# A change to a kernel

A Trainium2 kernel in Tile for eight cores. Each change is traced through the code before it is run; then its result is given, and at the end why.

## The reference

~~~python
import numpy as np
import jax
import jax.numpy as jnp
def _softmax(x, axis=-1):
    return jax.nn.softmax(x, axis=axis)
def _gelu(x):
    return jax.nn.gelu(x, approximate=True)
def _silu(x):
    return jax.nn.silu(x)
def _sigmoid(x):
    return jax.nn.sigmoid(x)
def _layernorm(x, axis=-1, eps=1e-05):
    m = jnp.mean(x, axis=axis, keepdims=True)
    v = jnp.var(x, axis=axis, keepdims=True)
    return (x - m) / jnp.sqrt(v + eps)
def _scatter_add(tgt, idx, src, axis=0):
    return tgt.at[idx].add(src)
def _segment_sum(src, seg, n):
    return jax.ops.segment_sum(src, seg, n)
kernel_name = 'mk_recurrent_d1_jaxref_r8_319757'
def setup_float32(seed: int=0):
    np.random.seed(seed)
    _w = jnp.asarray
    def _L0_attn_setup():
        import jax, jax.numpy as jnp
        import numpy as np
        D_MODEL = 128
        N_SCALES = 2
        R_MIN, R_MAX = (0.9, 0.999)
        TH_MIN, TH_MAX = (0.01, 1.0)
        B, S, D_IN = (4, 512, 128)
        D_PER = D_MODEL // N_SCALES
        def _scan_op(q_i, q_j):
            a_i, b_i = q_i
            a_j, b_j = q_j
            return (a_i * a_j, a_j * b_i + b_j)
        key = jax.random.key(0)
        ks = jax.random.split(key, 16)
        scale = 1.0 / np.sqrt(D_IN)
        inp = {'x': jax.random.normal(ks[0], (B, S, D_IN), jnp.float32)}
        k = 1
        for i in range(N_SCALES):
            inp[f'W_re{i}'] = jax.random.normal(ks[k], (D_IN, D_PER), jnp.float32) * scale
            k += 1
            inp[f'b_re{i}'] = jnp.zeros((D_PER,), jnp.float32)
            inp[f'W_im{i}'] = jax.random.normal(ks[k], (D_IN, D_PER), jnp.float32) * scale
            k += 1
            inp[f'b_im{i}'] = jnp.zeros((D_PER,), jnp.float32)
        inp['W_gate'] = jax.random.normal(ks[k], (D_MODEL, D_MODEL), jnp.float32) * (1.0 / np.sqrt(D_MODEL))
        inp['b_gate'] = jnp.zeros((D_MODEL,), jnp.float32)
        return inp
    _L0_attn_in = _L0_attn_setup()
    def _L0_ffn_setup():
        import jax, jax.numpy as jnp
        import numpy as np
        B, T, D = (1, 128, 128)
        E, S, H = (8, 2, 512)
        key = jax.random.key(0)
        kx, kg, k1, k2, k3 = jax.random.split(key, 5)
        X = jax.random.normal(kx, (B, T, D), jnp.float32)
        Wg = jax.random.normal(kg, (D, E), jnp.float32) * 0.02
        bg = jnp.zeros((E,), jnp.float32)
        W1 = jax.random.normal(k1, (E, D, H), jnp.float32) * 0.02
        W3 = jax.random.normal(k3, (E, D, H), jnp.float32) * 0.02
        W2 = jax.random.normal(k2, (E, H, D), jnp.float32) * 0.02
        return {'X': X, 'Wg': Wg, 'bg': bg, 'W1': W1, 'W2': W2, 'W3': W3}
    _L0_ffn_in = _L0_ffn_setup()
    _d = {'L0_attn_x': _L0_attn_in['x'], 'L0_attn_W_re0': _L0_attn_in['W_re0'], 'L0_attn_b_re0': _L0_attn_in['b_re0'], 'L0_attn_W_im0': _L0_attn_in['W_im0'], 'L0_attn_b_im0': _L0_attn_in['b_im0'], 'L0_attn_W_re1': _L0_attn_in['W_re1'], 'L0_attn_b_re1': _L0_attn_in['b_re1'], 'L0_attn_W_im1': _L0_attn_in['W_im1'], 'L0_attn_b_im1': _L0_attn_in['b_im1'], 'L0_attn_W_gate': _L0_attn_in['W_gate'], 'L0_attn_b_gate': _L0_attn_in['b_gate'], 'L0_ffn_Wg': _L0_ffn_in['Wg'], 'L0_ffn_bg': _L0_ffn_in['bg'], 'L0_ffn_W1': _L0_ffn_in['W1'], 'L0_ffn_W2': _L0_ffn_in['W2'], 'L0_ffn_W3': _L0_ffn_in['W3']}
    _x0 = _d['L0_attn_x']
    _d['L0_attn_x'] = jax.random.normal(jax.random.fold_in(jax.random.key(0), 1), (16, 256, 128), dtype=_x0.dtype)
    del _x0
    return _d
def reference_float32(L0_attn_x, L0_attn_W_re0, L0_attn_b_re0, L0_attn_W_im0, L0_attn_b_im0, L0_attn_W_re1, L0_attn_b_re1, L0_attn_W_im1, L0_attn_b_im1, L0_attn_W_gate, L0_attn_b_gate, L0_ffn_Wg, L0_ffn_bg, L0_ffn_W1, L0_ffn_W2, L0_ffn_W3):
    def _L0_attn_ref(x, W_re0, b_re0, W_im0, b_im0, W_re1, b_re1, W_im1, b_im1, W_gate, b_gate):
        import jax, jax.numpy as jnp
        import numpy as np
        D_MODEL = 128
        N_SCALES = 2
        R_MIN, R_MAX = (0.9, 0.999)
        TH_MIN, TH_MAX = (0.01, 1.0)
        B, S, D_IN = (4, 512, 128)
        D_PER = D_MODEL // N_SCALES
        def _scan_op(q_i, q_j):
            a_i, b_i = q_i
            a_j, b_j = q_j
            return (a_i * a_j, a_j * b_i + b_j)
        r_vals = np.linspace(R_MAX, R_MIN, N_SCALES)
        th_vals = np.linspace(TH_MIN, TH_MAX, N_SCALES)
        Ws = [(W_re0, b_re0, W_im0, b_im0), (W_re1, b_re1, W_im1, b_im1)]
        h_scales = []
        for i in range(N_SCALES):
            r = float(r_vals[i])
            theta = float(th_vals[i])
            a_c = np.complex64(r * np.exp(1j * theta))
            W_re, b_re, W_im, b_im = Ws[i]
            b = (x @ W_re + b_re + 1j * (x @ W_im + b_im)).astype(jnp.complex64) * (1.0 - r)
            a = jnp.full(b.shape, a_c, dtype=jnp.complex64)
            _, h = jax.lax.associative_scan(_scan_op, (a, b), axis=1)
            h_scales.append(h.real)
        h = jnp.concatenate(h_scales, axis=-1)
        gate = jax.nn.sigmoid(h @ W_gate + b_gate)
        return gate * h
    def _L0_ffn_ref(X, Wg, bg, W1, W2, W3):
        import jax, jax.numpy as jnp
        import numpy as np
        B, T, D = (1, 128, 128)
        E, S, H = (8, 2, 512)
        logits = jnp.einsum('btd,de->bte', X, Wg) + bg
        topv, topi = jax.lax.top_k(logits, S)
        w = jax.nn.softmax(topv, axis=-1)
        xs = X[:, :, None, :] * w[..., None]
        out = X
        for e in range(E):
            h = jax.nn.silu(jnp.einsum('btsd,dh->btsh', xs, W1[e])) * jnp.einsum('btsd,dh->btsh', xs, W3[e])
            y = jnp.einsum('btsh,hd->btsd', h, W2[e])
            mask = (topi == e)[..., None]
            out = out + jnp.where(mask, y, 0.0).sum(axis=2)
        return out
    x = L0_attn_x
    xn = _layernorm(x, axis=-1)
    s = _L0_attn_ref(xn, L0_attn_W_re0, L0_attn_b_re0, L0_attn_W_im0, L0_attn_b_im0, L0_attn_W_re1, L0_attn_b_re1, L0_attn_W_im1, L0_attn_b_im1, L0_attn_W_gate, L0_attn_b_gate)
    g = _silu(_L0_ffn_ref(xn, L0_ffn_Wg, L0_ffn_bg, L0_ffn_W1, L0_ffn_W2, L0_ffn_W3))
    x = x + s * g
    return x
_drawn_inputs = setup_float32
def setup_float32(seed=0):
    import zlib
    import numpy as np
    out = dict(_drawn_inputs(seed))
    spreads = {'L0_attn_b_re0': (0.0, 0.8),
     'L0_attn_b_im0': (0.0, 0.8),
     'L0_attn_b_re1': (0.0, 0.8),
     'L0_attn_b_im1': (0.0, 0.8),
     'L0_attn_b_gate': (0.0, 0.8),
     'L0_ffn_bg': (0.0, 0.8)}
    factors = {'L0_attn_W_re0': 8.0,
     'L0_attn_W_im0': 8.0,
     'L0_attn_W_gate': 8.0,
     'L0_ffn_Wg': 8.0,
     'L0_ffn_W1': 8.0,
     'L0_ffn_W2': 8.0,
     'L0_ffn_W3': 8.0}
    for name, (base, spread) in spreads.items():
        noise = np.random.default_rng([zlib.crc32(name.encode()), seed]).standard_normal(out[name].shape)
        drawn = base * np.exp(spread * noise) if base else spread * noise
        out[name] = jnp.asarray(drawn.astype(out[name].dtype))
    for name, factor in factors.items():
        out[name] = (out[name] * factor).astype(out[name].dtype)
    return out
def setup_inputs():
    return {k: jnp.asarray(v).astype(jnp.bfloat16) for k, v in setup_float32(0).items()}
def reference(**inputs):
    out = reference_float32(**{k: v.astype(jnp.float32) for k, v in inputs.items()})
    return jax.tree.map(lambda v: v.astype(jnp.bfloat16), out)
~~~

## The kernel

This version passes the check below.

~~~python
import ml_dtypes
import numpy as np
from concourse import bass, mybir
from concourse.libnrt import (
    PhysicalAddress,
    get_dma_mask_from_physical,
    logical_to_physical_core_id,
)
AF = mybir.ActivationFunctionType
OP = mybir.AluOpType
AX = mybir.AxisListType
BF = mybir.dt.bfloat16
F32 = mybir.dt.float32
I32 = mybir.dt.int32
ET = mybir.EngineType
E, D, H = 8, 128, 512
R_SC = (0.999, 0.9)
TH_SC = (0.01, 1.0)
def input_shard_spec():
    return {"L0_attn_x": (("core_a", "core_b", "hbm"), None, None)}
def _small_consts():
    eye = np.eye(128)
    cen = eye - 1.0 / 128
    return np.concatenate([eye, 0.5 * eye, cen], 1).astype(ml_dtypes.bfloat16)
def _scan_consts():
    p = np.arange(128)
    out = np.zeros((128, 4, 3, 128))
    for s in range(2):
        r, th = R_SC[s], TH_SC[s]
        for i, d in enumerate((-1, 0, 1)):
            k = 2 * (p[None, :] - p[:, None]) + d
            mag = np.where(k >= 0, 0.5 * (1 - r) * r ** np.maximum(k, 0), 0.0)
            out[:, 2 * s, i] = mag * np.cos(th * k)
            out[:, 2 * s + 1, i] = -mag * np.sin(th * k)
    return out.reshape(128, -1).astype(ml_dtypes.bfloat16)
def kernel(tc, ins, outs):
    nc = tc.nc
    out = outs[0]
    P = "L0_attn_"
    x = ins[P + "x"]
    cs_d = nc.inline_tensor(_small_consts(), name="k_small")
    tt_d = nc.inline_tensor(_scan_consts(), name="k_scan")
    pe, act, dve, pool, sp = nc.tensor, nc.scalar, nc.vector, nc.gpsimd, nc.sync
    with (
        tc.sbuf_pool(name="sb", bufs=1) as sb,
        tc.sbuf_pool(name="wk", bufs=3) as wk,
        tc.psum_pool(name="psa", bufs=2) as psA,
        tc.psum_pool(name="psb", bufs=3) as psB,
        tc.psum_pool(name="psm", bufs=1) as psM,
        tc.psum_pool(name="pso", bufs=2) as psO,
    ):
        recv = [sb.tile([128, 8, 256], BF, name=f"recv{h}") for h in range(2)]
        for h in range(2):
            pool.memset(recv[h][:], 0.0)
        with tc.collective(
            replica_groups=[list(range(8))], shared_outs=[r[:] for r in recv], sems=2
        ) as cc:
            x_sb = sb.tile([128, 4, 128], BF, name="x_sb")
            sp.dma_start(
                out=x_sb[:].rearrange("p (b c) d -> p b (c d)", c=2),
                in_=x.rearrange("b (p c) d -> p b (c d)", c=2),
            )
            cs = sb.tile([128, 384], BF, name="cs")
            act.dma_start(out=cs[:], in_=cs_d[:, :])
            eye, heye, cen = cs[:, 0:128], cs[:, 128:256], cs[:, 256:384]
            wg = sb.tile([128, E], BF, name="wg")
            sp.dma_start(out=wg[:], in_=ins["L0_ffn_Wg"][:, :])
            bg = sb.tile([128, E], BF, name="bg")
            pool.dma_start(out=bg[:], in_=ins["L0_ffn_bg"][:].partition_broadcast(128))
            wb = sb.tile([128, 4, 64], BF, name="wb")
            bb = sb.tile([1, 4, 64], BF, name="bb")
            for i, nm in enumerate(("re0", "im0", "re1", "im1")):
                act.dma_start(out=wb[:, i, :], in_=ins[P + "W_" + nm][:, :])
                pool.dma_start(out=bb[:, i, :], in_=ins[P + "b_" + nm][:].unsqueeze(0))
            w1 = sb.tile([128, E, H], BF, name="w1")
            w3 = sb.tile([128, E, H], BF, name="w3")
            w2 = sb.tile([128, E, 4, D], BF, name="w2")
            W1, W3 = (ins["L0_ffn_" + k].rearrange("e d h -> d e h") for k in ("W1", "W3"))
            W2 = ins["L0_ffn_W2"].rearrange("e (p j) d -> p e j d", j=4)
            tt = sb.tile([128, 4, 384], BF, name="tt")
            def load_w(lo, hi):
                sl = slice(lo, hi)
                sp.dma_start(out=w1[:, sl], in_=W1[:, sl])
                sp.dma_start(out=w3[:, sl], in_=W3[:, sl])
                sp.dma_start(out=w2[:, sl], in_=W2[:, sl])
            load_w(0, 1)
            sp.dma_start(out=tt[:].rearrange("p a b -> p (a b)"), in_=tt_d[:, :])
            wgate = sb.tile([128, 128], BF, name="wgate")
            sp.dma_start(out=wgate[:], in_=ins[P + "W_gate"][:, :])
            bgate = sb.tile([128, 1], BF, name="bgate")
            pool.dma_start(out=bgate[:], in_=ins[P + "b_gate"][:].unsqueeze(1))
            load_w(1, 2)
            load_w(2, 4)
            load_w(4, 6)
            load_w(6, 8)
            ones = sb.tile([1, 128], BF, name="ones")
            dve.memset(ones[:], 1.0)
            tie = sb.tile([128, 4, E], I32, name="tie")
            pool.iota(tie[:], [[0, 4], [-1, E]], base=7, channel_multiplier=0)
            ps_xt = psA.tile([128, 512], BF, name="ps_xt", tag="A")
            for c in range(4):
                pe.transpose(ps_xt[:, c * 128:(c + 1) * 128], x_sb[:, c, :], eye)
            xt = sb.tile([128, 512], BF, name="xt")
            act.copy(xt[:], ps_xt[:])
            ps_wg = psB.tile([128, E], F32, name="ps_wg", tag="B")
            pe.matmul(ps_wg[:], cen, wg[:])
            wghl = sb.tile([128, 2, E], BF, name="wghl")
            dve.tensor_copy(wghl[:, 0, :], ps_wg[:])
            dve.tensor_tensor(wghl[:, 1, :], ps_wg[:], wghl[:, 0, :], OP.subtract)
            ps_l = psM.tile([128, 4, E], F32, name="ps_l", tag="M")
            for c in range(4):
                for k in range(2):
                    pe.matmul(ps_l[:, c, :], xt[:, c * 128:(c + 1) * 128], wghl[:, k, :],
                              start=(k == 0), stop=(k == 1))
            st = sb.tile([128, 4, 6], F32, name="st")
            mv = sb.tile([128, 4, 2], F32, name="mv")
            for c in range(4):
                dve.bn_stats(st[:, c, :], x_sb[:, c, :])
            for c in range(4):
                dve.bn_aggr(mv[:, c, :], st[:, c, :])
            rstd = sb.tile([128, 4, 1], F32, name="rstd")
            eps = sb.tile([128, 1], F32, name="eps")
            dve.memset(eps[:], 1e-5)
            sd = sb.tile([128, 4, 1], F32, name="sd")
            act.activation(sd[:], mv[:, :, 1:2], AF.Sqrt, bias=eps[:])
            dve.reciprocal(rstd[:], sd[:])
            xn = sb.tile([128, 4, 128], BF, name="xn")
            for c in range(4):
                dve.tensor_scalar(xn[:, c, :], x_sb[:, c, :], mv[:, c, 0:1], rstd[:, c, :],
                                  OP.subtract, OP.mult)
            l0 = sb.tile([128, 4, E], F32, name="l0")
            dve.tensor_tensor(l0[:], ps_l[:], rstd[:].to_broadcast([128, 4, E]), OP.mult)
            l1 = sb.tile([128, 4, E], F32, name="l1")
            dve.tensor_tensor(l1[:], l0[:], bg[:].unsqueeze(1).to_broadcast([128, 4, E]), OP.add)
            lg = sb.tile([128, 4, E], F32, name="lg")
            dve.scalar_tensor_tensor(lg[:].bitcast(I32), l1[:].bitcast(I32), -8, tie[:],
                                     OP.bitwise_and, OP.bitwise_or)
            m8 = sb.tile([128, 4, 8], F32, name="m8")
            for c in range(4):
                dve.max(m8[:, c, :], lg[:, c, :])
            sm = sb.tile([128, 4, 1], F32, name="sm")
            dve.tensor_tensor(sm[:], m8[:, :, 0:1], m8[:, :, 1:2], OP.add)
            u = sb.tile([128, 4, E], F32, name="u")
            dve.scalar_tensor_tensor(u[:], lg[:], 2.0, sm[:].to_broadcast([128, 4, E]),
                                     OP.mult, OP.subtract)
            th = sb.tile([128, 4, E], F32, name="th")
            act.activation(th[:], u[:], AF.Tanh, scale=0.5)
            mk = sb.tile([128, 4, E], F32, name="mk")
            dve.tensor_tensor(mk[:], lg[:], m8[:, :, 1:2].to_broadcast([128, 4, E]), OP.is_ge)
            wt = sb.tile([128, 4, E], BF, name="wt")
            dve.scalar_tensor_tensor(wt[:], th[:], 1.0, mk[:], OP.add, OP.mult)
            ps_xn = psA.tile([128, 512], BF, name="ps_xn", tag="A")
            for c in range(4):
                pe.transpose(ps_xn[:, c * 128:(c + 1) * 128], xn[:, c, :], eye)
            xnt = sb.tile([128, 512], BF, name="xnt")
            act.copy(xnt[:], ps_xn[:])
            xs = [sb.tile([128, 512], BF, name=f"xs{e}") for e in range(E)]
            def make_xs(e):
                ps_w = psM.tile([128, 512], F32, name="ps_w", tag="M")
                for c in range(4):
                    pe.matmul(ps_w[:, c * 128:(c + 1) * 128],
                              wt[:, c, e:e + 1].to_broadcast([128, 128]), heye)
                if e < 2:
                    dve.tensor_tensor(xs[e][:], ps_w[:], xnt[:], OP.mult)
                else:
                    wbc = wk.tile([128, 512], BF, name="wbc")
                    act.copy(wbc[:], ps_w[:])
                    pool.tensor_tensor(xs[e][:], wbc[:], xnt[:], OP.mult)
            make_xs(0)
            ps_b = [psB.tile([128, 2, 256], F32, name="ps_b", tag="B") for _ in range(2)]
            bt = sb.tile([128, 4, 256], BF, name="bt")
            for c in range(4):
                pb = ps_b[c // 2][:, c % 2, :]
                pe.matmul(pb, xnt[:, c * 128:(c + 1) * 128], wb[:].rearrange("p a b -> p (a b)"),
                          start=True, stop=False)
                pe.matmul(pb, ones[:], bb[:].rearrange("p a b -> p (a b)"), start=False, stop=True)
            for i in range(2):
                act.copy(bt[:, 2 * i:2 * i + 2, :], ps_b[i][:])
            ps_h = psB.tile([128, 512], F32, name="ps_h", tag="B")
            for b in range(2):
                for s in range(2):
                    o = ps_h[s * 64:(s + 1) * 64, b * 256:(b + 1) * 256]
                    n = 0
                    for ri in range(2):
                        k = 2 * s + ri
                        for c in range(2):
                            pe.matmul(o, bt[:, 2 * b + c, k * 64:(k + 1) * 64],
                                      tt[:, k, (1 - c) * 128:(1 - c) * 128 + 256],
                                      start=(n == 0), stop=(n == 3))
                            n += 1
            h2 = sb.tile([128, 512], BF, name="h2")
            act.copy(h2[:], ps_h[:])
            ps_g = psA.tile([128, 512], F32, name="ps_g", tag="A")
            pe.matmul(ps_g[:], wgate[:], h2[:])
            hbg = sb.tile([128, 1], F32, name="hbg")
            dve.tensor_scalar(hbg[:], bgate[:], 0.5, None, OP.mult)
            tg = sb.tile([128, 512], BF, name="tg")
            act.activation(tg[:], ps_g[:], AF.Tanh, bias=hbg[:])
            s_g = sb.tile([128, 512], BF, name="s_g")
            dve.scalar_tensor_tensor(s_g[:], tg[:], 1.0, h2[:], OP.add, OP.mult)
            make_xs(1)
            acc = [psO.tile([128, 256], F32, name="acc", tag="O") for _ in range(2)]
            units = [(h, e, jp) for h in range(2) for e in range(E) for jp in range(2)]
            hid = {}
            def up(i):
                h, e, jp = units[i]
                cols = slice(h * 256, (h + 1) * 256)
                pa = psA.tile([128, 2, 256], F32, name="pa", tag="A")
                pb = psB.tile([128, 2, 256], F32, name="pb", tag="B")
                for w, pt in ((w1, pa), (w3, pb)):
                    for jj in range(2):
                        j = 2 * jp + jj
                        pe.matmul(pt[:, jj, :], w[:, e, :].rearrange("d (p j) -> d j p", j=4)[:, j, :],
                                  xs[e][:, cols])
                sa = wk.tile([128, 2, 256], BF, name="sa")
                act.activation(sa[:], pa[:], AF.Silu)
                hd = wk.tile([128, 2, 256], BF, name="hd")
                dve.tensor_tensor(hd[:], pb[:], sa[:], OP.mult)
                hid[i] = hd
            def down(i):
                h, e, jp = units[i]
                if e == 0 and jp == 0:
                    pe.matmul(acc[h][:], eye, xnt[:, h * 256:(h + 1) * 256], start=True, stop=False)
                hd = hid.pop(i)
                for jj in range(2):
                    j = 2 * jp + jj
                    pe.matmul(acc[h][:], w2[:, e, j, :], hd[:, jj, :], start=False,
                              stop=(e == E - 1 and j == 3))
            def finish(h):
                cols = slice(h * 256, (h + 1) * 256)
                g = wk.tile([128, 256], BF, name="g")
                act.activation(g[:], acc[h][:], AF.Silu)
                sg = wk.tile([128, 256], BF, name="sg")
                dve.tensor_tensor(sg[:], g[:], s_g[:, cols], OP.mult)
                ps_t = psM.tile([128, 256], BF, name="ps_t", tag="M")
                for c in range(2):
                    pe.transpose(ps_t[:, c * 128:(c + 1) * 128], sg[:, c * 128:(c + 1) * 128], eye)
                mine = sb.tile([128, 256], BF, name=f"mine{h}")
                dve.tensor_tensor(mine[:], ps_t[:],
                                  x_sb[:, 2 * h:2 * h + 2, :].rearrange("p c d -> p (c d)"), OP.add)
                rows = out[:, :, :].rearrange("(r h) (p c) d -> h p r (c d)", h=2, c=2)[h]
                for arm in tc.SwitchCoreId([ET.Pool], n=256):
                    me = arm.logical % 8
                    base = arm.logical - me
                    ph = int(arm) % 128
                    if me == 0:
                        tot = 0
                        for r in range(1, 8):
                            src = logical_to_physical_core_id(base + r, arm.node_id_4, trn_type="TRN2")
                            tot += bin(get_dma_mask_from_physical(src, ph)).count("1")
                        cc.wait_entry_barrier(synchronizes=[recv[h][:]])
                        cc.wait_inc(cc.sems[h], tot, acquire=[recv[h][:]])
                    else:
                        dst = logical_to_physical_core_id(base, arm.node_id_4, trn_type="TRN2")
                        pa = PhysicalAddress.from_phys(dst, node_id=arm.node_id_4)
                        cc.remote_dma(recv[h][:, me, :], mine[:], remote_sem=cc.sems[h],
                                      pid=pa.pnc, routing_id=pa.rid,
                                      dma_engine_mask=get_dma_mask_from_physical(ph, dst))
                sp.dma_start(out=rows[:, 0, :], in_=mine[:])
                sp.dma_start(out=rows[:, 1:, :], in_=recv[h][:, 1:, :])
            n = len(units)
            for i in range(n + 2):
                if i < n:
                    up(i)
                    h, e, jp = units[i]
                    if h == 0 and jp == 0 and e + 2 < E:
                        make_xs(e + 2)
                if i >= 2:
                    down(i - 2)
                    if i - 2 == n // 2 - 1:
                        finish(0)
            finish(1)
~~~

## The check

Each version is built for the chip and then run in the instruction-level simulator with its race detector on. The run must end, and the outputs must be finite and agree with the reference within bounds. A version can fail by a data race, a semaphore race, a deadlock, NaN or inf, wrong values, a read of memory that it has not written, or a refusal by the build. The simulator fills memory that was never written with NaN and refuses most reads of bytes that still belong to an earlier tile. Tile gives a tile its slot at its first write; tiles of one tag take their slots in the order in which the code first writes them, while other ready work may be reordered; a deadlock over slots is found when the kernel is built. The race detector takes semaphore waits and drains, with what follows from them, as order. Queue order serves between TensorE's matmuls and transposes, except in the row-tile case below; on another engine it does not order a compute instruction's write after an earlier compute instruction's read, whatever the distance. It also counts as data races, when nothing orders them, two engines on one PSUM bank and 32-partition quadrant, reads included; two matmuls from different row tiles of one tiling mode into one bank and quadrant; and two Pool instructions in which different Q7 cores both read or both write the same 16 partitions, the cores being counted from each operand's start partition. A wait on an engine's compute instruction covers its earlier compute instructions. Most reads of SBUF or PSUM bytes last written under another tensor's name are refused, padding included.

## Change 1, to the kernel above

~~~diff
--- before.py
+++ after.py
@@ -1,6 +1,6 @@
 import ml_dtypes
 import numpy as np
-from concourse import bass, mybir
+from concourse import bass, dve_ops, mybir
 from concourse.libnrt import (
     PhysicalAddress,
     get_dma_mask_from_physical,
@@ -10,18 +10,42 @@
 OP = mybir.AluOpType
 AX = mybir.AxisListType
 BF = mybir.dt.bfloat16
+F16 = mybir.dt.float16
 F32 = mybir.dt.float32
 I32 = mybir.dt.int32
+U16 = mybir.dt.uint16
 ET = mybir.EngineType
 E, D, H = 8, 128, 512
+CAP = 256
+PADC = 264
+BIG = 3.38e38
+RND16 = 1.5 * 2.0 ** 27
 R_SC = (0.999, 0.9)
 TH_SC = (0.01, 1.0)
+GRP = ((0, 3), (3, 6), (6, 8))
 def input_shard_spec():
     return {"L0_attn_x": (("core_a", "core_b", "hbm"), None, None)}
-def _small_consts():
+def _consts_a():
     eye = np.eye(128)
-    cen = eye - 1.0 / 128
-    return np.concatenate([eye, 0.5 * eye, cen], 1).astype(ml_dtypes.bfloat16)
+    return np.concatenate([eye, eye - 1.0 / 128], 1).astype(ml_dtypes.bfloat16)
+def _consts_b():
+    p = np.arange(128)
+    low = (p[:, None] < p[None, :]).astype(np.float64)
+    one = np.ones((128, 128))
+    eb = np.zeros((128, 4 * E))
+    eb[0] = np.tile(256.0 * np.arange(E), 4)
+    eb[1] = -7.5
+    return np.concatenate([low, one, eb], 1).astype(ml_dtypes.bfloat16)
+def _consts_c():
+    p = np.arange(128)
+    it16 = np.tile(p % 16 - 7.5, (128, 1))
+    col = np.tile(16 * np.arange(128), (128, 1))
+    val = np.stack([k * 256 + c * 128 + p for k in range(2) for b in range(2) for c in range(2)], 1)
+    blk = (p[:, None] // 16 == np.arange(8)[None, :]).astype(np.float64)
+    sel = (p[:, None] % 16 == p[None, :] % 16).astype(np.float64)
+    rst = np.tile((np.arange(16) % 8 != 0).astype(np.float64), (128, 1))
+    eb = np.tile(256.0 * (np.arange(16) % 8), (128, 1))
+    return np.concatenate([it16, col, val, blk, sel, rst, eb], 1).astype(np.float16)
 def _scan_consts():
     p = np.arange(128)
     out = np.zeros((128, 4, 3, 128))
@@ -38,7 +62,9 @@
     out = outs[0]
     P = "L0_attn_"
     x = ins[P + "x"]
-    cs_d = nc.inline_tensor(_small_consts(), name="k_small")
+    ca_d = nc.inline_tensor(_consts_a(), name="k_a")
+    cb_d = nc.inline_tensor(_consts_b(), name="k_b")
+    cc_d = nc.inline_tensor(_consts_c(), name="k_c")
     tt_d = nc.inline_tensor(_scan_consts(), name="k_scan")
     pe, act, dve, pool, sp = nc.tensor, nc.scalar, nc.vector, nc.gpsimd, nc.sync
     with (
@@ -46,31 +72,37 @@
         tc.sbuf_pool(name="wk", bufs=3) as wk,
         tc.psum_pool(name="psa", bufs=2) as psA,
         tc.psum_pool(name="psb", bufs=3) as psB,
-        tc.psum_pool(name="psm", bufs=1) as psM,
-        tc.psum_pool(name="pso", bufs=2) as psO,
+        tc.psum_pool(name="psy", bufs=1) as psY,
     ):
+        x_sb = sb.tile([128, 4, 128], BF, name="x_sb")
         recv = [sb.tile([128, 8, 256], BF, name=f"recv{h}") for h in range(2)]
         for h in range(2):
-            pool.memset(recv[h][:], 0.0)
+            dve.memset(recv[h][:], 0.0)
         with tc.collective(
             replica_groups=[list(range(8))], shared_outs=[r[:] for r in recv], sems=2
         ) as cc:
-            x_sb = sb.tile([128, 4, 128], BF, name="x_sb")
             sp.dma_start(
                 out=x_sb[:].rearrange("p (b c) d -> p b (c d)", c=2),
                 in_=x.rearrange("b (p c) d -> p b (c d)", c=2),
             )
-            cs = sb.tile([128, 384], BF, name="cs")
-            act.dma_start(out=cs[:], in_=cs_d[:, :])
-            eye, heye, cen = cs[:, 0:128], cs[:, 128:256], cs[:, 256:384]
+            ca = sb.tile([128, 256], BF, name="ca")
+            act.dma_start(out=ca[:], in_=ca_d[:, :])
+            eye, cen = ca[:, 0:128], ca[:, 128:256]
             wg = sb.tile([128, E], BF, name="wg")
             sp.dma_start(out=wg[:], in_=ins["L0_ffn_Wg"][:, :])
             bg = sb.tile([128, E], BF, name="bg")
             pool.dma_start(out=bg[:], in_=ins["L0_ffn_bg"][:].partition_broadcast(128))
+            cb = sb.tile([128, 288], BF, name="cb")
+            pool.dma_start(out=cb[:], in_=cb_d[:, :])
+            low, one, eb = cb[:, 0:128], cb[:, 128:256], cb[:, 256:288]
+            ck = sb.tile([128, 432], F16, name="ck")
+            act.dma_start(out=ck[:], in_=cc_d[:, :])
+            it16, col16, valc = ck[:, 0:128], ck[:, 128:256], ck[:, 256:264]
+            blk, sel, rst, eb2 = ck[:, 264:272], ck[:, 272:400], ck[:, 400:416], ck[:, 416:432]
             wb = sb.tile([128, 4, 64], BF, name="wb")
             bb = sb.tile([1, 4, 64], BF, name="bb")
             for i, nm in enumerate(("re0", "im0", "re1", "im1")):
-                act.dma_start(out=wb[:, i, :], in_=ins[P + "W_" + nm][:, :])
+                pool.dma_start(out=wb[:, i, :], in_=ins[P + "W_" + nm][:, :])
                 pool.dma_start(out=bb[:, i, :], in_=ins[P + "b_" + nm][:].unsqueeze(0))
             w1 = sb.tile([128, E, H], BF, name="w1")
             w3 = sb.tile([128, E, H], BF, name="w3")
@@ -78,6 +110,8 @@
             W1, W3 = (ins["L0_ffn_" + k].rearrange("e d h -> d e h") for k in ("W1", "W3"))
             W2 = ins["L0_ffn_W2"].rearrange("e (p j) d -> p e j d", j=4)
             tt = sb.tile([128, 4, 384], BF, name="tt")
+            wgate = sb.tile([128, 128], BF, name="wgate")
+            bgate = sb.tile([1, 128], BF, name="bgate")
             def load_w(lo, hi):
                 sl = slice(lo, hi)
                 sp.dma_start(out=w1[:, sl], in_=W1[:, sl])
@@ -85,49 +119,64 @@
                 sp.dma_start(out=w2[:, sl], in_=W2[:, sl])
             load_w(0, 1)
             sp.dma_start(out=tt[:].rearrange("p a b -> p (a b)"), in_=tt_d[:, :])
-            wgate = sb.tile([128, 128], BF, name="wgate")
-            sp.dma_start(out=wgate[:], in_=ins[P + "W_gate"][:, :])
-            bgate = sb.tile([128, 1], BF, name="bgate")
-            pool.dma_start(out=bgate[:], in_=ins[P + "b_gate"][:].unsqueeze(1))
             load_w(1, 2)
             load_w(2, 4)
             load_w(4, 6)
             load_w(6, 8)
+            pool.dma_start(out=wgate[:], in_=ins[P + "W_gate"][:, :])
+            pool.dma_start(out=bgate[:], in_=ins[P + "b_gate"][:].unsqueeze(0))
+            ctx = tc.manual_schedule(engines={ET.PE, ET.Activation, ET.DVE})
+            ctx.__enter__()
+            act.preload_act_table_set("sqrt_and_others") if 0 else None
+            eps = sb.tile([128, 1], F32, name="eps")
+            dve.memset(eps[:], 1e-5)
+            zero = sb.tile([128, 512], BF, name="zero")
+            dve.memset(zero[:], 0.0)
             ones = sb.tile([1, 128], BF, name="ones")
             dve.memset(ones[:], 1.0)
+            val = sb.tile([128, 8], F32, name="val")
+            dve.tensor_copy(val[:], valc)
             tie = sb.tile([128, 4, E], I32, name="tie")
             pool.iota(tie[:], [[0, 4], [-1, E]], base=7, channel_multiplier=0)
-            ps_xt = psA.tile([128, 512], BF, name="ps_xt", tag="A")
+            idx = [sb.tile([128, 130], U16, name=f"idx{b}") for b in range(2)]
+            idy = [sb.tile([128, 34], U16, name=f"idy{b}") for b in range(2)]
+            yall = [sb.tile([128, 768], BF, name=f"yall{b}") for b in range(2)]
+            for b in range(2):
+                pool.memset(idx[b][:, 128:130], 0)
+                pool.memset(idy[b][:, 32:34], 0)
+                pool.memset(yall[b][:], 0.0)
+            y_ps = psY.tile([128, 2, CAP], F32, name="y_ps")
+            pe.matmul(y_ps[:].rearrange("p a b -> p (a b)"), zero[:, 0:128], zero[:])
+            ps_xt = psB.tile([128, 512], BF, name="ps_xt", tag="B")
             for c in range(4):
                 pe.transpose(ps_xt[:, c * 128:(c + 1) * 128], x_sb[:, c, :], eye)
-            xt = sb.tile([128, 512], BF, name="xt")
-            act.copy(xt[:], ps_xt[:])
             ps_wg = psB.tile([128, E], F32, name="ps_wg", tag="B")
             pe.matmul(ps_wg[:], cen, wg[:])
+            xt = sb.tile([128, 512], BF, name="xt")
+            for i in range(2):
+                act.copy(xt[:, i * 256:(i + 1) * 256], ps_xt[:, i * 256:(i + 1) * 256])
+            st = sb.tile([128, 4, 6], F32, name="st")
+            mv = sb.tile([128, 4, 2], F32, name="mv")
+            for c in range(4):
+                dve.bn_stats(st[:, c, :], x_sb[:, c, :])
+            for c in range(4):
+                dve.bn_aggr(mv[:, c, :], st[:, c, :])
             wghl = sb.tile([128, 2, E], BF, name="wghl")
             dve.tensor_copy(wghl[:, 0, :], ps_wg[:])
             dve.tensor_tensor(wghl[:, 1, :], ps_wg[:], wghl[:, 0, :], OP.subtract)
-            ps_l = psM.tile([128, 4, E], F32, name="ps_l", tag="M")
+            ps_l = psB.tile([128, 4, E], F32, name="ps_l", tag="B")
             for c in range(4):
                 for k in range(2):
                     pe.matmul(ps_l[:, c, :], xt[:, c * 128:(c + 1) * 128], wghl[:, k, :],
                               start=(k == 0), stop=(k == 1))
-            st = sb.tile([128, 4, 6], F32, name="st")
-            mv = sb.tile([128, 4, 2], F32, name="mv")
-            for c in range(4):
-                dve.bn_stats(st[:, c, :], x_sb[:, c, :])
-            for c in range(4):
-                dve.bn_aggr(mv[:, c, :], st[:, c, :])
-            rstd = sb.tile([128, 4, 1], F32, name="rstd")
-            eps = sb.tile([128, 1], F32, name="eps")
-            dve.memset(eps[:], 1e-5)
             sd = sb.tile([128, 4, 1], F32, name="sd")
             act.activation(sd[:], mv[:, :, 1:2], AF.Sqrt, bias=eps[:])
+            rstd = sb.tile([128, 4, 1], F32, name="rstd")
             dve.reciprocal(rstd[:], sd[:])
             xn = sb.tile([128, 4, 128], BF, name="xn")
             for c in range(4):
-                dve.tensor_scalar(xn[:, c, :], x_sb[:, c, :], mv[:, c, 0:1], rstd[:, c, :],
-                                  OP.subtract, OP.mult)
+                pool.tensor_scalar(xn[:, c, :], x_sb[:, c, :], mv[:, c, 0:1], rstd[:, c, :],
+                                   OP.subtract, OP.mult)
             l0 = sb.tile([128, 4, E], F32, name="l0")
             dve.tensor_tensor(l0[:], ps_l[:], rstd[:].to_broadcast([128, 4, E]), OP.mult)
             l1 = sb.tile([128, 4, E], F32, name="l1")
@@ -138,106 +187,218 @@
             m8 = sb.tile([128, 4, 8], F32, name="m8")
             for c in range(4):
                 dve.max(m8[:, c, :], lg[:, c, :])
-            sm = sb.tile([128, 4, 1], F32, name="sm")
-            dve.tensor_tensor(sm[:], m8[:, :, 0:1], m8[:, :, 1:2], OP.add)
-            u = sb.tile([128, 4, E], F32, name="u")
-            dve.scalar_tensor_tensor(u[:], lg[:], 2.0, sm[:].to_broadcast([128, 4, E]),
-                                     OP.mult, OP.subtract)
-            th = sb.tile([128, 4, E], F32, name="th")
-            act.activation(th[:], u[:], AF.Tanh, scale=0.5)
-            mk = sb.tile([128, 4, E], F32, name="mk")
+            mk = sb.tile([128, 4, E], BF, name="mk")
             dve.tensor_tensor(mk[:], lg[:], m8[:, :, 1:2].to_broadcast([128, 4, E]), OP.is_ge)
-            wt = sb.tile([128, 4, E], BF, name="wt")
-            dve.scalar_tensor_tensor(wt[:], th[:], 1.0, mk[:], OP.add, OP.mult)
-            ps_xn = psA.tile([128, 512], BF, name="ps_xn", tag="A")
+            ps_r = psB.tile([128, 4, E], F32, name="ps_r", tag="B")
+            pe.matmul(ps_r[:].rearrange("p c e -> p (c e)"), one, eb, start=True, stop=False)
+            pe.matmul(ps_r[:].rearrange("p c e -> p (c e)"), low,
+                      mk[:].rearrange("p c e -> p (c e)"), start=False, stop=False)
+            mk4 = mk[:].rearrange("p (b c) e -> p b c e", c=2)
+            pe.matmul(ps_r[:].rearrange("p (b c) e -> p b c e", c=2)[:, :, 1, :], one,
+                      mk4[:, :, 0, :], start=False, stop=True)
+            ps_c = psB.tile([128, 2, E], F32, name="ps_c", tag="B")
+            for c in range(2):
+                pe.matmul(ps_c[:], one, mk4[:, :, c, :], start=(c == 0), stop=(c == 1))
+            dm = sb.tile([128, 4], F32, name="dm")
+            dve.tensor_tensor(dm[:], m8[:, :, 0], m8[:, :, 1], OP.subtract)
+            th = sb.tile([128, 4], F32, name="th")
+            act.activation(th[:], dm[:], AF.Tanh, scale=0.5)
+            oh = sb.tile([128, 2, 4, E], BF, name="oh")
+            dve.tensor_tensor(
+                oh[:], lg[:].unsqueeze(1).to_broadcast([128, 2, 4, E]),
+                m8[:, :, 0:2].rearrange("p q k -> p k q").unsqueeze(3).to_broadcast([128, 2, 4, E]),
+                OP.is_equal)
+            wt = sb.tile([128, 2, 4], F32, name="wt")
+            for k in range(2):
+                dve.tensor_scalar(wt[:, k, :], th[:], 0.5 - k, 0.5, OP.mult, OP.add)
+            pr = sb.tile([128, 2, 4, E], F32, name="pr")
+            dve.tensor_tensor(pr[:], oh[:], ps_r[:].unsqueeze(1).to_broadcast([128, 2, 4, E]), OP.mult)
+            pos = sb.tile([128, 8], F32, name="pos")
+            dve.tensor_reduce(pos[:], pr[:].rearrange("p k q e -> p (k q) e"), AX.X, OP.add)
+            hi = sb.tile([128, 8], F32, name="hi")
+            dve.tensor_scalar(hi[:], pos[:], RND16, RND16, OP.add, OP.subtract)
+            lo = sb.tile([128, 8], F32, name="lo")
+            dve.tensor_tensor(lo[:], pos[:], hi[:], OP.subtract)
+            av = sb.tile([128, 8, 128], F16, name="av")
+            ob = sb.tile([128, 8, 128], F16, name="ob")
+            xw = sb.tile([128, 2, 4, 128], BF, name="xw")
+            xwt = [sb.tile([128, 512], BF, name=f"xwt{b}") for b in range(2)]
+            xs = [[sb.tile([128, (hi_ - lo_) * CAP + 8], BF, name=f"xs{b}{g}")
+                   for g, (lo_, hi_) in enumerate(GRP)] for b in range(2)]
+            def weigh(b):
+                for c in range(2):
+                    q = 2 * b + c
+                    act.activation(xw[:, 0, q, :], xn[:, q, :], AF.Copy, scale=wt[:, 0, q:q + 1])
+                    pool.tensor_scalar(xw[:, 1, q, :], xn[:, q, :], wt[:, 1, q:q + 1], None, OP.mult)
+                ps = psA.tile([128, 512], BF, name="ps_xw", tag="A")
+                for k in range(2):
+                    for c in range(2):
+                        j = 2 * k + c
+                        pe.transpose(ps[:, j * 128:(j + 1) * 128], xw[:, k, 2 * b + c, :], eye)
+                act.copy(xwt[b][:], ps[:])
+            def index(b):
+                ps = psB.tile([128, 128], F32, name="ps_i", tag="B")
+                for n_, (k, c) in enumerate(((0, 0), (0, 1), (1, 0), (1, 1))):
+                    q = k * 4 + 2 * b + c
+                    dve.tensor_scalar(ob[:, q, :], col16, hi[:, q:q + 1], None, OP.is_equal)
+                    dve.tensor_scalar(av[:, q, :], it16, lo[:, q:q + 1], val[:, q:q + 1],
+                                      OP.is_equal, OP.mult)
+                    pe.matmul(ps[:], av[:, q, :], ob[:, q, :],
+                              start=(n_ == 0), stop=(n_ == 3))
+                dve.tensor_copy(idx[b][:, 0:128], ps[:])
+            def gather(b):
+                for g, (lo_, hi_) in enumerate(GRP):
+                    n_ = (hi_ - lo_) * CAP
+                    n_ += 4 if n_ % 6 else 0
+                    c0 = lo_ * CAP // 16
+                    pool.indirect_copy(xs[b][g][:, :n_], xwt[b][:],
+                                       idx[b][:, c0:c0 + (n_ + 15) // 16], True)
+            weigh(0)
+            index(0)
+            gather(0)
+            nrow = sb.tile([1, 16], U16, name="nrow")
+            dve.tensor_scalar(nrow[:], ps_c[0:1].rearrange("p b e -> p (b e)"), 1.0, None, OP.max)
+            inc = sb.tile([128, 16], F32, name="inc")
+            dve.tensor_tensor_scan(inc[:], rst, ps_c[:].rearrange("p b e -> p (b e)"), 0.0,
+                                   OP.mult, OP.add)
+            off = sb.tile([128, 16], F32, name="off")
+            dve.tensor_tensor(off[:], inc[:], ps_c[:].rearrange("p b e -> p (b e)"), OP.subtract)
+            orow = sb.tile([1, 16], U16, name="orow")
+            dve.tensor_copy(orow[:], off[0:1, :])
+            why = "counts of at most 256 tokens and their prefix sums, by construction"
+            def load(row, eng, mx, mn):
+                return nc.values_load_multi_w_load_instructions(
+                    row[0:1, :], engines=(eng,), min_val=mn, max_val=mx,
+                    skip_runtime_bounds_check_because=why)[1]
+            npe = load(nrow, ET.PE, CAP, 1)
+            nact = load(nrow, ET.Activation, CAP, 1)
+            ndve = load(nrow, ET.DVE, CAP, 1)
+            oact = load(orow, ET.Activation, 512, 0)
+            weigh(1)
+            index(1)
+            gather(1)
+            ps_xn = psB.tile([128, 512], BF, name="ps_xn", tag="B")
             for c in range(4):
                 pe.transpose(ps_xn[:, c * 128:(c + 1) * 128], xn[:, c, :], eye)
             xnt = sb.tile([128, 512], BF, name="xnt")
             act.copy(xnt[:], ps_xn[:])
-            xs = [sb.tile([128, 512], BF, name=f"xs{e}") for e in range(E)]
-            def make_xs(e):
-                ps_w = psM.tile([128, 512], F32, name="ps_w", tag="M")
-                for c in range(4):
-                    pe.matmul(ps_w[:, c * 128:(c + 1) * 128],
-                              wt[:, c, e:e + 1].to_broadcast([128, 128]), heye)
-                if e < 2:
-                    dve.tensor_tensor(xs[e][:], ps_w[:], xnt[:], OP.mult)
-                else:
-                    wbc = wk.tile([128, 512], BF, name="wbc")
-                    act.copy(wbc[:], ps_w[:])
-                    pool.tensor_tensor(xs[e][:], wbc[:], xnt[:], OP.mult)
-            make_xs(0)
-            ps_b = [psB.tile([128, 2, 256], F32, name="ps_b", tag="B") for _ in range(2)]
+            ps_b = psA.tile([128, 4, 256], F32, name="ps_b", tag="A")
             bt = sb.tile([128, 4, 256], BF, name="bt")
             for c in range(4):
-                pb = ps_b[c // 2][:, c % 2, :]
-                pe.matmul(pb, xnt[:, c * 128:(c + 1) * 128], wb[:].rearrange("p a b -> p (a b)"),
-                          start=True, stop=False)
-                pe.matmul(pb, ones[:], bb[:].rearrange("p a b -> p (a b)"), start=False, stop=True)
-            for i in range(2):
-                act.copy(bt[:, 2 * i:2 * i + 2, :], ps_b[i][:])
+                pe.matmul(ps_b[:, c, :], xnt[:, c * 128:(c + 1) * 128],
+                          wb[:].rearrange("p a b -> p (a b)"), start=True, stop=False)
+                pe.matmul(ps_b[:, c, :], ones[:], bb[:].rearrange("p a b -> p (a b)"),
+                          start=False, stop=True)
+            act.copy(bt[:, 0:2], ps_b[:, 0:2])
+            dve.tensor_copy(bt[:, 2:4], ps_b[:, 2:4])
             ps_h = psB.tile([128, 512], F32, name="ps_h", tag="B")
             for b in range(2):
                 for s in range(2):
                     o = ps_h[s * 64:(s + 1) * 64, b * 256:(b + 1) * 256]
-                    n = 0
+                    n_ = 0
                     for ri in range(2):
                         k = 2 * s + ri
                         for c in range(2):
                             pe.matmul(o, bt[:, 2 * b + c, k * 64:(k + 1) * 64],
                                       tt[:, k, (1 - c) * 128:(1 - c) * 128 + 256],
-                                      start=(n == 0), stop=(n == 3))
-                            n += 1
+                                      start=(n_ == 0), stop=(n_ == 3))
+                            n_ += 1
             h2 = sb.tile([128, 512], BF, name="h2")
             act.copy(h2[:], ps_h[:])
-            ps_g = psA.tile([128, 512], F32, name="ps_g", tag="A")
-            pe.matmul(ps_g[:], wgate[:], h2[:])
-            hbg = sb.tile([128, 1], F32, name="hbg")
+            hbg = sb.tile([1, 128], BF, name="hbg")
             dve.tensor_scalar(hbg[:], bgate[:], 0.5, None, OP.mult)
-            tg = sb.tile([128, 512], BF, name="tg")
-            act.activation(tg[:], ps_g[:], AF.Tanh, bias=hbg[:])
-            s_g = sb.tile([128, 512], BF, name="s_g")
-            dve.scalar_tensor_tensor(s_g[:], tg[:], 1.0, h2[:], OP.add, OP.mult)
-            make_xs(1)
-            acc = [psO.tile([128, 256], F32, name="acc", tag="O") for _ in range(2)]
-            units = [(h, e, jp) for h in range(2) for e in range(E) for jp in range(2)]
+            ps_g = psB.tile([128, 4, 128], F32, name="ps_g", tag="B")
+            for c in range(4):
+                pe.matmul(ps_g[:, c, :], h2[:, c * 128:(c + 1) * 128], wgate[:], start=True, stop=False)
+                pe.matmul(ps_g[:, c, :], ones[:], hbg[:], start=False, stop=True)
+            ps_t = psB.tile([128, 4, 128], BF, name="ps_t", tag="B")
+            for c in range(4):
+                pe.transpose(ps_t[:, c, :], h2[:, c * 128:(c + 1) * 128], eye)
+            tg = sb.tile([128, 4, 128], BF, name="tg")
+            act.activation(tg[:], ps_g[:], AF.Tanh)
+            s_g = sb.tile([128, 4, 128], BF, name="s_g")
+            dve.scalar_tensor_tensor(s_g[:], tg[:], 1.0, ps_t[:], OP.add, OP.mult)
+            dif = sb.tile([128, 2, 1, E], F32, name="dif")
+            dve.tensor_tensor(dif[:].rearrange("p b o e -> p (b o e)"), off[:], eb2, OP.subtract)
+            dsel = sb.tile([128, 2, 4, E], F32, name="dsel")
+            dif4 = sb.tile([128, 4, E], F32, name="dif4")
+            dve.tensor_copy(dif4[:].rearrange("p (b c) e -> p b c e", c=2),
+                            dif[:].to_broadcast([128, 2, 2, E]))
+            dve.tensor_tensor(dsel[:], oh[:], dif4[:].unsqueeze(1).to_broadcast([128, 2, 4, E]), OP.mult)
+            dps = sb.tile([128, 8], F32, name="dps")
+            dve.tensor_reduce(dps[:], dsel[:].rearrange("p k q e -> p (k q) e"), AX.X, OP.add)
+            cps = sb.tile([128, 8], F32, name="cps")
+            dve.scalar_tensor_tensor(cps[:], dps[:], 7.5, pos[:], OP.add, OP.add)
+            cbk = sb.tile([128, 8, 8], F16, name="cbk")
+            dve.tensor_tensor(cbk[:], cps[:].unsqueeze(2).to_broadcast([128, 8, 8]),
+                              blk.unsqueeze(1).to_broadcast([128, 8, 8]), OP.mult)
+            ps_j = psB.tile([128, 2, 2, 16], F32, name="ps_j", tag="B")
+            pe.matmul(ps_j[:].rearrange("p k b c -> p (k b c)"), sel,
+                      cbk[:].rearrange("p q w -> p (q w)"))
+            for b in range(2):
+                dve.tensor_copy(idy[b][:, 0:32].rearrange("p (k c) -> p k c", k=2), ps_j[:, :, b, :])
+            units = [(b, e) for b in range(2) for e in range(E)]
+            rpe = [pe.shape_register(i) for i in range(16)]
+            ract = [[act.shape_register(2 * i + k) for k in range(2)] for i in range(16)]
+            rdve = [[dve.shape_register(2 * i + k) for k in range(2)] for i in range(16)]
             hid = {}
+            def shapes(i):
+                if i % 4 == 0:
+                    pe.move_shape(rpe[i:i + 4], [[(1, npe[j])] for j in range(i, i + 4)])
+                if i % 2 == 0:
+                    act.move_shape(ract[i] + ract[i + 1],
+                                   [[(1, nact[j]), (s, 4)] for j in (i, i + 1) for s in (CAP, PADC)])
+                    dve.move_shape(rdve[i] + rdve[i + 1],
+                                   [[(1, ndve[j]), (s, 2)] for j in (i, i + 1) for s in (CAP, PADC)])
             def up(i):
-                h, e, jp = units[i]
-                cols = slice(h * 256, (h + 1) * 256)
-                pa = psA.tile([128, 2, 256], F32, name="pa", tag="A")
-                pb = psB.tile([128, 2, 256], F32, name="pb", tag="B")
-                for w, pt in ((w1, pa), (w3, pb)):
+                b, e = units[i]
+                g = min(e // 3, 2)
+                xe = xs[b][g][:, (e - GRP[g][0]) * CAP:(e - GRP[g][0] + 1) * CAP].shape_from_register(rpe[i])
+                pa = psA.tile([128, 4, CAP], F32, name="pa", tag="A")
+                w1e = w1[:, e, :].rearrange("d (p j) -> d j p", j=4)
+                w3e = w3[:, e, :].rearrange("d (p j) -> d j p", j=4)
+                for j in range(4):
+                    pe.matmul(pa[:, j, :].shape_from_register(rpe[i]), w1e[:, j, :], xe)
+                sa = wk.tile([128, 4, PADC], BF, name="sa")
+                act.activation(sa[:, :, 0:CAP].shape_from_register(ract[i][1]),
+                               pa[:].shape_from_register(ract[i][0]), AF.Silu)
+                hd = wk.tile([128, 4, PADC], BF, name="hd")
+                for jp in range(2):
+                    pb = psB.tile([128, 2, CAP], F32, name="pb", tag="B")
                     for jj in range(2):
-                        j = 2 * jp + jj
-                        pe.matmul(pt[:, jj, :], w[:, e, :].rearrange("d (p j) -> d j p", j=4)[:, j, :],
-                                  xs[e][:, cols])
-                sa = wk.tile([128, 2, 256], BF, name="sa")
-                act.activation(sa[:], pa[:], AF.Silu)
-                hd = wk.tile([128, 2, 256], BF, name="hd")
-                dve.tensor_tensor(hd[:], pb[:], sa[:], OP.mult)
+                        pe.matmul(pb[:, jj, :].shape_from_register(rpe[i]), w3e[:, 2 * jp + jj, :], xe)
+                    js = slice(2 * jp, 2 * jp + 2)
+                    dve.custom_op(dve_ops.TENSOR_MUL_SAT,
+                                  out=hd[:, js, 0:CAP].shape_from_register(rdve[i][1]),
+                                  in0=pb[:].shape_from_register(rdve[i][0]),
+                                  in1=sa[:, js, 0:CAP].shape_from_register(rdve[i][1]),
+                                  s0=BIG, s1=-BIG)
                 hid[i] = hd
             def down(i):
-                h, e, jp = units[i]
-                if e == 0 and jp == 0:
-                    pe.matmul(acc[h][:], eye, xnt[:, h * 256:(h + 1) * 256], start=True, stop=False)
+                b, e = units[i]
                 hd = hid.pop(i)
-                for jj in range(2):
-                    j = 2 * jp + jj
-                    pe.matmul(acc[h][:], w2[:, e, j, :], hd[:, jj, :], start=False,
-                              stop=(e == E - 1 and j == 3))
+                yp = y_ps[:, i % 2, :]
+                for j in range(4):
+                    pe.matmul(yp.shape_from_register(rpe[i]), w2[:, e, j, :],
+                              hd[:, j, 0:CAP].shape_from_register(rpe[i]),
+                              start=(j == 0), stop=(j == 3))
+                act.copy(yall[b][:, bass.ds(oact[i], CAP)], yp)
             def finish(h):
-                cols = slice(h * 256, (h + 1) * 256)
-                g = wk.tile([128, 256], BF, name="g")
-                act.activation(g[:], acc[h][:], AF.Silu)
-                sg = wk.tile([128, 256], BF, name="sg")
-                dve.tensor_tensor(sg[:], g[:], s_g[:, cols], OP.mult)
-                ps_t = psM.tile([128, 256], BF, name="ps_t", tag="M")
+                yg = sb.tile([128, 516], BF, name=f"yg{h}")
+                pool.indirect_copy(yg[:], yall[h][:, 0:512], idy[h][:, 0:33], True)
+                acc = psB.tile([128, 2, 128], F32, name="acc", tag="B")
                 for c in range(2):
-                    pe.transpose(ps_t[:, c * 128:(c + 1) * 128], sg[:, c * 128:(c + 1) * 128], eye)
+                    pe.matmul(acc[:, c, :], eye, xn[:, 2 * h + c, :], start=True, stop=False)
+                    for k in range(2):
+                        o = k * 256 + c * 128
+                        pe.matmul(acc[:, c, :], yg[:, o:o + 128], eye, start=False, stop=(k == 1))
+                g = wk.tile([128, 2, 128], BF, name="g")
+                act.activation(g[:], acc[:], AF.Silu)
+                sg = wk.tile([128, 2, 128], BF, name="sg")
+                dve.tensor_tensor(sg[:], g[:], s_g[:, 2 * h:2 * h + 2, :], OP.mult)
                 mine = sb.tile([128, 256], BF, name=f"mine{h}")
-                dve.tensor_tensor(mine[:], ps_t[:],
-                                  x_sb[:, 2 * h:2 * h + 2, :].rearrange("p c d -> p (c d)"), OP.add)
+                dve.tensor_tensor(mine[:].rearrange("p (c d) -> p c d", c=2), sg[:],
+                                  x_sb[:, 2 * h:2 * h + 2, :], OP.add)
                 rows = out[:, :, :].rearrange("(r h) (p c) d -> h p r (c d)", h=2, c=2)[h]
                 for arm in tc.SwitchCoreId([ET.Pool], n=256):
                     me = arm.logical % 8
@@ -259,14 +420,13 @@
                 sp.dma_start(out=rows[:, 0, :], in_=mine[:])
                 sp.dma_start(out=rows[:, 1:, :], in_=recv[h][:, 1:, :])
             n = len(units)
-            for i in range(n + 2):
+            for i in range(n + 1):
                 if i < n:
+                    shapes(i)
                     up(i)
-                    h, e, jp = units[i]
-                    if h == 0 and jp == 0 and e + 2 < E:
-                        make_xs(e + 2)
-                if i >= 2:
-                    down(i - 2)
-                    if i - 2 == n // 2 - 1:
+                if i >= 1:
+                    down(i - 1)
+                    if i - 1 == n // 2 - 1:
                         finish(0)
             finish(1)
+            ctx.__exit__(None, None, None)
~~~

### Trace

1. Hunks in order.
- Constants: `k_small` becomes `k_a` (eye, cen), `k_b` (low, one, eb) and `k_c` (fp16 tables).
- Pools: `psM` and `psO` go; `psY` (one buffer) comes.
- `recv` memsets move from Pool to DVE; `x_sb` is allocated before the collective; `wb`, `wgate` and `bgate` load from the Pool queue.
- A manual schedule covers PE, Activation and DVE. New `idx`, `idy`, `yall` and `y_ps`.
- Routing: `mk`, `ps_r`, `ps_c`, `oh`, `pos`, `hi`, `lo`, then `weigh`, `index`, `gather`.
- Counts go into registers (`npe`, `nact`, `ndve`, `oact`). The gate is computed with tokens on partitions.
- `up` and `down` run over 16 units with register shapes. `finish` gathers with `idy` and accumulates in `acc`.

2. PSUM space. Tag A's largest tile is `pa`/`ps_b`, [128,4,256] F32 = 4096 bytes, two banks, two slots: 4 banks. Tag B: three 2 KiB slots. `y_ps`: 2·256·4 = 2048 bytes. 4+3+1 = 8 banks, exactly what exists. SBUF: the weights take 24 KiB per partition and the new tiles a few tens of KiB, far below the limit.

3. Positions. `pe.matmul(ps_r..., one, eb, start=True...)` sums the rows of `eb`: 256e and −7.5, each exact in bf16 (at most 1792). `low` adds the count of earlier tokens in the block, and the third matmul adds block c=0's count to c=1. Its bits are already set by the first matmul over all 32 columns, so it accumulates. Only c=1 columns see `stop=True`; the Trainium skill says that flag has no effect on the chip, and two matmuls ending with `stop=False` lose nothing.

4. Rounding. `RND16` = 1.5·2^27 has an fp32 spacing of 16. For slot 16a+r, pos = 16a + (r−7.5), so `hi` = 16a and `lo` = r−7.5 for r=0 (−7.5) and r=15 (7.5) alike. `col` reaches 2032, exact in fp16; `val` reaches 511, exact too.

5. Does the index table agree with `xwt`? `val` is k·256+c·128+p in order k,b,c, which is q = k·4+2b+c. `xwt` column blocks are j = 2k+c. They agree. Each (m, n) of `ps_i` receives at most one token, since top-2 experts are distinct once `tie` makes the low three bits unique. Empty slots give 0, a valid column.

6. Gather bounds. Groups: 768, 768, and 512 → 512%6 = 2 → 516. The last uses `idx[b][:, 96:129]`; column 128 is zeroed by `pool.memset(idx[b][:, 128:130], 0)`. Outputs are 776, 776 and 520 wide, so 516 fits. Every expert's 256 columns are written before PE reads them.

7. Register shapes and unwritten PSUM. `up` writes `pa[:, j, 0:n]`; ACT reads `[(1,n),(256,4)]`, exactly those elements, and writes `sa` with row step 264, matching `PADC`. DVE reads `pb` with step 256 and `sa` with step 264, two rows each. `down` reads `hd[:, j, 0:n]`. Nothing beyond n is read. Then `act.copy(yall..., yp)` reads all 256 columns though only n were written: is the tail NaN? The line `pe.matmul(y_ps..., zero[:, 0:128], zero[:])` wrote the whole bank first, so the tail is zero or an older expert's value.

8. Does that tail spoil `yall`? Unit e writes 256 columns at off[e]; later experts overwrite from off[e+1] on. ACT copies run in code order. Counts per b sum to 512, so columns 0..511 end correct. A zero count for e=7 gives offset 512, ending at 768, the tile's width. A count of 0 is raised to 1 by `OP.max`; its single stray column is overwritten or lies outside 0..511.

9. `y_ps` halves share a bank. For i=1, `start=True` clears bits of the whole bank, but unit 0's group has finished and only data is needed. PE writing one half while ACT reads the other would collide; dependency tracking by bank serialises them, through one tile name. `ps_b`'s halves, read by ACT and DVE, lie in different banks.

10. Return path. `off` = scan minus count, with `rst` zero at e=0 of each b. `cps` = (off−256e)+7.5+pos = off+rank. Output column k·256+c·128+p needs its index at partition p%16, column k·16+c·8+p//16; `cbk` times `sel` gives q·8+w, viewed as [k][b][c w]. It matches. `idy` column 32 is zeroed, and 516 needs 33 columns. `acc` is xn + two transposed slices: reference `X + sum`.

11. Gate. `h2` holds half of h, `hbg` half the bias, so (tanh+1)·h2 is right. `ps_t` transposes h2 to token rows, matching `s_g[:, c, :]`. `hbg` is read with K=1 from partition 0, as `bb` is; four `ps_g` groups run one after another, so no open group loses bits.

12. Slots under fixed order. Tag B order: ps_xt, ps_wg, ps_l, ps_r, ps_c, ps_i, ps_i, ps_xn, ps_h, ps_g, ps_t, ps_j, then pb pairs, with `acc` of `finish(0)` after unit 8's pair and `acc` of `finish(1)` last. `ps_xn` may need `ps_c`'s slot; its last reader `off` is issued on DVE before `index(1)`, whose matmuls precede `ps_xn` on PE. ps_j needs `ps_h`, freed by the earlier `h2` copy. In the loop `hd` of unit i reuses i−3, consumed by `down(i−3)`; `acc` in `finish(0)` waits only for DVE reads already issued and a Pool gather. On Pool, core 0's wait at h=0 needs only peers' first halves, and `gather(1)` precedes it because PE issues up(8) first. No cycle.

13. Legality. DVE instructions take one PSUM tensor each (`pr`, `inc`, `off`, `s_g`, `pb`). Pool touches only SBUF. Both pointer scalars of `av` are F32. `BIG` 3.38e38 is below bf16's maximum. The `if 0` preload is never evaluated. Definitions of `custom_op`, `shape_register`, `indirect_copy` and `values_load_multi...` are not printed, including any register limit (32 values on ACT) or the `% 6` rule.

14. Moved writers. `recv` is zeroed by DVE before the collective opens; the shared tiles are still written before any remote arrival. `x_sb` is written by the same DMA. `mk4`, `xn` and `wt` are written in full before use.

15. Forecast: no failing line was found. The riskiest access is the full-width read of `y_ps` after a short write, closed by the zero matmul. What remains is a build refusal over registers or shape APs, which no printed line supports. A pass is expected.

Verdict before the run: it passes the check (chance of passing: 77 in 100).

### Result

The version passed the check.

## Why change 1 passed

A near version gave wrong values:

~~~text
AssertionError: relative error 3.625192e-02 > 2e-2
assert 0.03625192068160346 < 0.02
~~~

From that version to this one:

~~~diff
--- before.py
+++ after.py
@@ -20,5 +20,5 @@
 PADC = 264
 BIG = 3.38e38
-RND16 = float(2 ** 27)
+RND16 = 1.5 * 2.0 ** 27
 R_SC = (0.999, 0.9)
 TH_SC = (0.01, 1.0)
~~~

The most fragile line is `dve.tensor_scalar(hi[:], pos[:], RND16, RND16, OP.add, OP.subtract)`, which must round `pos` to a multiple of 16. The deciding rule is fp32 arithmetic on the code's numbers, with VectorE computing in fp32 as the Trainium skill states.

`pos` is 256e + rank − 7.5, so for expert 0 and ranks 0 to 7 it is negative. Around 1.5·2^27 the fp32 spacing is 16 on both sides, so −7.5 gives `hi` 0 and `lo` −7.5; both match entries of `col16` and `it16`.

The near version used `float(2 ** 27)`. A negative `pos` drops the sum below 2^27, where the spacing is 8. Ranks 0 to 3 (−7.5 to −4.5) then round to −8, and no entry of `col16` is −8. Their one-hot rows in `ob` are empty, so `idx` stays 0 there and `gather` fetches column 0 of `xwt` for those four slots. The return path uses `pos`, not `hi`, and still reads those slots. Up to four expert-0 tokens per `b` therefore get another token's output: finite but wrong, which fits `relative error 3.625192e-02 > 2e-2`. The message names no line, but `RND16` is the only difference.

The trace in hindsight. The forecast was right. Step 4 decided it: a spacing of 16 at 1.5·2^27 and `hi` = 16a down to −7.5. It did not say that the factor 1.5 keeps negative `pos` out of the finer binade; the near run shows that need.

Step 12 is false in "On Pool, core 0's wait at h=0": `cc.wait_inc`, here without `block_collective=True`, executes nothing and holds no engine; later accesses of `recv[h]` wait. Its "because PE issues up(8) first" covers only the first group of `gather(1)`, the one that up(8) reads; since `cc.wait_inc` holds nothing here, no deadlock turns on it.

Step 13 left `custom_op`, `shape_register`, `indirect_copy` and the register loads open as unprinted. The pass settles that the build accepts them; a chip run was not run.

To carry over. Where a change rounds by adding and subtracting a large fp32 constant, check the most negative operand as well: a power of two has half the spacing just below it, while 1.5 times that power keeps one spacing on both sides.
